# Image self-attention, multi-head attention and a routed expert MLP

A Trainium2 kernel in raw Bass, and a series of changes to it. Each change is traced through the code, then its result is given.

The kernel runs four phases in raw Bass: `conv_phase` (per-image attention and the projections for the heads), `head_phase` (32 heads of softmax attention), `output_phase` (projection, norm and routing) and `expert_phase` (39 tiles of 128 tokens through selected experts). Each phase opens one `nc.Block()` with a separate instruction stream per engine, and explicit semaphores order those streams. Heads pass through the DRAM scratch `qk_scr` and `v_scr` into four slots of `stk` and `vh`; `Heads.load` fills a slot and counts its DMAs on `stack_in[s]`. The first two slots are loaded while the conv phase is still running, so that the tensor engine can begin the score maxima of head 0 there. In the expert phase the sync queue pads `xs_scr`, then reads tile starts from `start_i` and expert numbers from `texp_i` to address its loads.

## The inputs

The reference program's inputs, by name, type and shape:

~~~text
x: float32 [4, 256, 32, 32]
L0_conv_wq: float32 [32, 256]
L0_conv_wk: float32 [32, 256]
L0_conv_wv: float32 [256, 256]
L0_conv_gamma: float32 [1]
L1_attn_gn_scale: float32 [256]
L1_attn_gn_bias: float32 [256]
L1_attn_w_qkv: float32 [256, 768]
L1_attn_b_qkv: float32 [768]
L1_attn_w_proj: float32 [256, 256]
L1_attn_b_proj: float32 [256]
L1_ffn_Wr: float32 [256, 8]
L1_ffn_br: float32 [8]
L1_ffn_W1: float32 [8, 256, 1024]
L1_ffn_b1: float32 [8, 1024]
L1_ffn_W2: float32 [8, 1024, 256]
L1_ffn_b2: float32 [8, 256]
~~~

## The kernel

This version passes the check below. Parts that the changes do not touch are left out, as marked.

~~~python
from contextlib import ExitStack
import numpy as np
import concourse.bass as bass
from concourse import mybir
F32 = mybir.dt.float32
F32R = mybir.dt.float32r
I32 = mybir.dt.int32
ALU = mybir.AluOpType
ACT = mybir.ActivationFunctionType
AX = mybir.AxisListType
P = 128
B, C, N = 4, 256, 1024
CT = C // P
NB = N // P
HALF = 512
D = 32
NH = C // D
HG = P // D
GROUPS = 32
E, H = 8, 1024
KC = H // P
TB = B * NB
TILES = TB + E - 1
REGION = TB * P + P
STACK = 3 * D
ROWS = STACK + 2
LN_EPS, GN_EPS = 1e-5, 1e-5
SCALE = float(1.0 / np.sqrt(D))
RSQRT_SEED = float(0x5F3759DF)
class Steps:
    def __init__(self, eng, sem, base=0):
        self.eng, self.sem, self.base, self.n = eng, sem, base, 0
    def did(self, ins):
        self.n += 1
        ins.then_inc(self.sem, 1)
    def wait(self):
        self.eng.wait_ge(self.sem, self.base + self.n)
def raw(ap):
    return ap.bitcast(F32)
def flat(bank_pair):
    return bank_pair.rearrange("p a n -> p (a n)")
# ... lines 42 to 53 left out
class Phase:
    def __init__(self, nc, ctx, tag):
        self.nc, self.ctx, self.tag = nc, ctx, tag
    def sb(self, name, shape, dt=F32):
        return self.ctx.enter_context(self.nc.sbuf_tensor(self.tag + name, shape, dt))
    def ps(self, name, shape):
        return self.ctx.enter_context(self.nc.psum_tensor(self.tag + name, shape, F32))
    def sems(self, *names):
        got = [self.ctx.enter_context(self.nc.semaphore(self.tag + n)) for n in names]
        return got if len(got) > 1 else got[0]
def over_blocks(row, n):
    return row.rearrange("p (o c) -> p o c", o=1).to_broadcast([P, n, row.shape[-1]])
def layer_norm(nc, st, done, lnt, res, mv, var, rstd, tmp):
    st.did(nc.vector.tensor_scalar(var[:, :], mv[:, :, 1], LN_EPS, None, ALU.add))
    st.wait()
    rsqrt(nc, st, rstd[:, :], var[:, :], tmp[:, :])
    for j in range(NB):
        last = nc.vector.tensor_scalar(lnt[:, j, :], res[:, j, :], mv[:, j, 0:1], rstd[:, j:j + 1],
                                       ALU.subtract, ALU.mult)
    last.then_inc(done, 1)
def moments(nc, st, mv, bst, pause):
    st.wait()
    nc.vector.memset(pause[:, :], 0.0)
    for j in range(NB):
        st.did(nc.vector.bn_aggr(mv[:, j, :], bst[:, j, :]))
def turn(nc, dst, blocks, ident):
    for j in range(NB):
        last = nc.tensor.transpose(dst[:, j // 4, j % 4 * P:(j % 4 + 1) * P], blocks(j), ident[:, :])
    return last
def by_token(nc, dst, src, w, q):
    for j in range(4):
        for t in range(CT):
            last = nc.tensor.matmul(dst[:, j // 2, j % 2 * C:(j % 2 + 1) * C],
                                    src[:, t, (4 * q + j) * P:(4 * q + j + 1) * P], w[:, t, :],
                                    start=(t == 0), stop=(t == CT - 1))
    return last
SLOTS = HG
LEAD = NB + NB // 2
EARLY = 2
STACK_DMAS = 5
class Heads:
    def __init__(self, nc, ctx, memory):
        self.nc, self.memory, sems = nc, memory, Phase(nc, ctx, "s_")
        self.stk, self.vh = [], []
        self.slots(range(EARLY))
        self.nmax = [self.sb(f"nmax{k}", [P, NB, 2]) for k in range(2)]
        self.nmaxes, self.msplit = self.sb("nmaxes", [P, NB]), self.sb("msplit", [P, 2 * NB], F32R)
        self.mrow = self.sb("mrow", [2 * NB, P], F32R)
        self.v_stored = sems.sems("v_stored")
        self.stack_in = [sems.sems(f"stack_in{s}") for s in range(SLOTS)]
        self.maxrow_in = [sems.sems(f"maxrow_in{s}") for s in range(SLOTS)]
        self.pe_max, self.pe_maxt, self.a_mrow = sems.sems("pe_max", "pe_maxt", "a_mrow")
        self.v_max, self.v_mh, self.v_split = sems.sems("v_max", "v_mh", "v_split")
    def sb(self, name, shape, dt=F32):
        return self.memory.enter_context(self.nc.sbuf_tensor("s_" + name, shape, dt, side="right"))
    def slots(self, which):
        for s in which:
            self.stk.append([self.sb(f"stk{s}{k}", [ROWS, N], F32R) for k in "nm"])
            self.vh.append(self.sb(f"vh{s}", [P, NB, D]))
    def loaded(self, sem_of, per, t, j):
        return sem_of[j % SLOTS], (t + j // SLOTS + 1) * per
    def load(self, sp, io, t, j):
        h, s = SLOTS * t + j, j % SLOTS
        q, k = (io["qk_scr"][i, bass.ds(h, 1)].rearrange("o s d n -> (o s d) n") for i in range(2))
        for dst, src in ((self.stk[s][0][0:2 * D, :], q), (self.stk[s][0][2 * D:STACK, :], q[0:D, :]),
                         (self.stk[s][1][0:D, :], k[0:D, :]), (self.stk[s][1][D:STACK, :], k)):
            sp.dma_start(raw(dst), src).then_inc(self.stack_in[s], 16)
        sp.dma_start(self.vh[s][:, :, :],
                     io["v_scr"][bass.ds(h, 1)].rearrange("o p (j d) -> p (o j) d", d=D)).then_inc(self.stack_in[s], 16)
    def maxima(self, pe, ps_m, g, s, nb, first=False):
        n_st, m_st = self.stk[s]
        for half in range(2):
            if not first:
                pe.wait_ge(self.v_max, 2 * g + half - 1)
            self.nc.tensor.matmul(ps_m[:, half, :], n_st[0:STACK, nb * P:(nb + 1) * P],
                                  m_st[0:STACK, half * HALF:(half + 1) * HALF], start=True, stop=True).then_inc(self.pe_max, 1)
    def block_max(self, dve, ps_m, g, k, nb):
        for half in range(2):
            dve.wait_ge(self.pe_max, 2 * g + half + 1)
            self.nc.vector.tensor_reduce(self.nmax[k][:, nb, half:half + 1], ps_m[:, half, :], AX.X, ALU.max,
                                         negate=True).then_inc(self.v_max, 1)
    def split_max(self, dve, t, j, first=False):
        h, nm, msplit = SLOTS * t + j, self.nmax[j % 2], self.msplit
        dve.wait_ge(self.v_max, 2 * NB * (h + 1))
        if not first:
            dve.wait_ge(self.pe_maxt, h)
        self.nc.vector.tensor_tensor(self.nmaxes[:, :], nm[:, :, 0], nm[:, :, 1], ALU.min).then_inc(self.v_mh, 1)
        dve.wait_ge(self.v_mh, 2 * h + 1)
        self.nc.vector.tensor_copy(msplit[:, 0:NB], self.nmaxes[:, :]).then_inc(self.v_mh, 1)
        dve.wait_ge(self.v_mh, 2 * h + 2)
        self.nc.vector.tensor_tensor(msplit[:, NB:2 * NB], self.nmaxes[:, :], raw(msplit[:, 0:NB]),
                                     ALU.subtract).then_inc(self.v_split, 1)
    def max_turn(self, pe, dst, ident, t, j):
        pe.wait_ge(self.v_split, SLOTS * t + j + 1)
        self.nc.tensor.transpose(dst[0:2 * NB, 0:P], raw(self.msplit[:, :]), ident[:, :]).then_inc(self.pe_maxt, 1)
    def next_rows(self, act, src, t, j, first=False):
        act.wait_ge(self.pe_maxt, SLOTS * t + j + 1)
        if not first:
            act.wait_ge(*self.loaded(self.maxrow_in, 32, t, j - 1))
        self.nc.scalar.activation(self.mrow[:, :], src[0:2 * NB, 0:P], ACT.Copy).then_inc(self.a_mrow, 1)
    def max_rows(self, sp, t, j):
        sp.wait_ge(self.a_mrow, SLOTS * t + j + 1)
        for part in range(2):
            sp.dma_start(raw(self.stk[j % SLOTS][0][STACK + part:STACK + part + 1, :]),
                         raw(self.mrow[part * NB:(part + 1) * NB, :])).then_inc(self.maxrow_in[j % SLOTS], 16)
def conv_phase(nc, io, keep, hd):
    with ExitStack() as ctx:
# ... lines 161 to 169 left out
        h_c = sb("h_c", [P, CT, N])
        vhead = keep["res0"][:, :, :].rearrange("p j c -> p (j c)").rearrange("p (h j d) -> p h j d", h=NH, j=NB)
        val = [sb(f"val{k}", [P, NB, C + 1]) for k in range(2)]
        stk = [[sb(f"stk{k}{x}", [ROWS, N], F32R) for x in "nm"] for k in range(2)]
        expd = sb("expd", [P, NB, N])
        hi0, lo0 = sb("conv_hi", [2 * D, N], F32R), sb("conv_lo", [2 * D, N], F32R)
# ... lines 176 to 201 left out
        PIECES = 4
        HEAD_BLOCKS = (2, 2, 2, 1, 1, 1, 1, 1, 1)
# ... lines 204 to 214 left out
        with nc.Block() as block:
            @block.sync
            def _(sp):
                def image_in(b):
                    sp.dma_start(x_c[:, :, :], io["x_c"][b].rearrange("(t p) n -> p t n", p=P)).then_inc(xc_in, 16)
                def stacks(b):
                    sp.wait_ge(v_lo0, b + 1)
                    if b >= 2:
                        sp.wait_ge(pe_exp, NB * (b - 1))
                    n_st, m_st = stk[b % 2]
                    q_hi, q_lo, k_hi, k_lo = hi0[0:D, :], lo0[0:D, :], hi0[D:2 * D, :], lo0[D:2 * D, :]
                    for st, parts in ((n_st, (k_hi, k_lo, k_hi)), (m_st, (q_hi, q_hi, q_lo))):
                        for r, part in enumerate(parts):
                            sp.dma_start(raw(st[r * D:(r + 1) * D, :]), raw(part)).then_inc(stack_in, 16)
                def max_rows(b):
                    sp.wait_ge(a_mrow, b + 1)
                    for part in range(2):
                        sp.dma_start(raw(stk[b % 2][0][STACK + part:STACK + part + 1, :]),
                                     raw(mrow[part * NB:(part + 1) * NB, :])).then_inc(maxrow_in, 16)
                def next_image(b):
                    if b < B:
                        sp.wait_ge(pe_v0, PIECES * b)
                        image_in(b)
                def heads_out(b):
                    for it in range(4):
                        g, k = it // 2, it % 2
                        if b == B - 1 and it == 3:
                            hd.max_rows(sp, 0, 0)
                        sp.wait_ge(v_lo, 4 * b + it + 1)
                        for part, s in enumerate((hi, lo)):
                            sp.dma_start(io["qk_scr"][k, b * NH + g * HG:b * NH + (g + 1) * HG, part], raw(s[it][:, :])).then_inc(spilled, 16)
                    if b + 2 < B:
                        max_rows(b + 2)
                    sp.wait_ge(v_v1, 2 * b + 2)
                    sp.dma_start(io["v_scr"][b * NH:(b + 1) * NH].rearrange("h p x -> p h x"),
                                 vhead[:, :, :, :].rearrange("p h j d -> p h (j d)")).then_inc(v_stored, 16)
                sp.dma_start(w_qk0[:, :, :], io["w_qk0"].rearrange("(t p) m -> p t m", p=P)).then_inc(qk0_in, 16)
                for half, arrived in enumerate((xc_half_in, xc_in)):
                    cols = slice(half * HALF, (half + 1) * HALF)
                    sp.dma_start(x_c[:, :, cols], io["x_c"][0, :, cols].rearrange("(t p) n -> p t n", p=P)).then_inc(arrived, 16)
                sp.dma_start(w_v0[:, :, :], io["w_v0"].rearrange("(t p) m -> p t m", p=P)).then_inc(v0_in, 16)
                for dst, src in consts:
                    sp.dma_start(dst, src).then_inc(consts_in, 16)
                stacks(0)
                next_image(1)
                max_rows(0)
                stacks(1)
                next_image(2)
                for b in range(B):
                    if b == 2:
                        sp.wait_ge(spilled, 128)
                        sp.wait_ge(v_stored, 16)
                        for j in range(EARLY):
                            hd.load(sp, io, 0, j)
                    if b:
                        heads_out(b - 1)
                    else:
# ... lines 272 to 276 left out
                for k in range(2):
                    sp.wait_ge(r_stored[k], 16 * B // 2)
                sp.wait_ge(spilled, 16 * 8 * B)
            @block.gpsimd
            def _(pool):
                def image_in(b):
                    pool.dma_start(x_t[b % 2][:, :, :], io["x_t"][b].rearrange("(j p) c -> p j c", p=P)).then_inc(xt_in[b % 2], 16)
# ... lines 284 to 299 left out
            def _(act):
                def project(b):
                    act.wait_ge(pe_qk0, b + 1)
                    if b:
                        act.wait_ge(stack_in, 96 * b)
                    nc.scalar.activation(hi0[:, :], flat(ps_m[0:2 * D]), ACT.Copy).then_inc(a_hi0, 1)
                def values_piece(b, n):
                    act.wait_ge(pe_v0, PIECES * b + n + 1)
                    if b >= 2:
                        act.wait_ge(pe_pv0, NB * (b - 1))
                    nc.scalar.activation(val[b % 2][:, 2 * n:2 * n + 2, 0:C],
                                         ps_v[:, n % 2, :].rearrange("p (j c) -> p j c", c=C), ACT.Copy).then_inc(a_v0, 1)
                def max_rows(b):
                    act.wait_ge(pe_maxt, b + 1)
                    if b:
                        act.wait_ge(maxrow_in, 32 * b)
                    nc.scalar.activation(mrow[:, :], turned_max, ACT.Copy).then_inc(a_mrow, 1)
                def exponentials(b, after):
                    for m in range(NB):
                        act.wait_ge(pe_exp, b * NB + m + 1)
                        if b:
                            act.wait_ge(pe_pv0, NB * b)
                        nc.scalar.activation(expd[:, m, :], flat(ps_e[m % 2]), ACT.Exp).then_inc(a_exp, 1)
                        if after and 1 <= m <= PIECES:
                            values_piece(b + 1, m - 1)
                def heads_in(b):
# ... lines 326 to 331 left out
                    for it in range(4):
                        if b == B - 1 and it == 3:
                            hd.next_rows(act, ps_v[:, 0, :], 0, 0, first=True)
                        act.wait_ge(pe_qk1, 4 * b + it + 1)
                        if b:
                            act.wait_ge(spilled, 128 * b)
                        nc.scalar.activation(hi[it][:, :], flat(ps_e[it % 2]), ACT.Identity,
                                             bias=b_qk1[:, it:it + 1]).then_inc(a_hi, 1)
                project(0)
                for n in range(PIECES):
# ... lines 342 to 353 left out
            def _(pe):
# ... lines 355 to 382 left out
                def maxima(b, nb):
                    n_st, m_st = stk[b % 2]
                    if nb == 0:
                        pe.wait_ge(stack_in, 96 * b + 96)
                    for half in range(2):
                        if b + nb:
                            pe.wait_ge(v_max, 2 * (b * NB + nb) + half - 1)
                        nc.tensor.matmul(ps_m[:, half, :], n_st[0:STACK, nb * P:(nb + 1) * P],
                                         m_st[0:STACK, half * HALF:(half + 1) * HALF], start=True, stop=True).then_inc(pe_max, 1)
                def max_turn(b):
                    pe.wait_ge(v_split, b + 1)
                    if b == 0:
                        pe.wait_ge(a_v0, PIECES)
                    else:
                        pe.wait_ge(v_res0, NB * b - 1)
                    nc.tensor.transpose(turned_max, raw(msplit[:, :]), ident[:, :]).then_inc(pe_maxt, 1)
                def scores(b, m):
                    n_st, m_st = stk[b % 2]
# ... lines 401 to 424 left out
                def norms(b, part):
# ... lines 426 to 429 left out
                    else:
# ... lines 431 to 436 left out
                        pe.wait_ge(v_sums, 2 * b + part)
                def heads_qk(b, it):
                    pe.wait_ge(a_h, 2 * b + 2)
                    if it >= 2:
                        pe.wait_ge(v_lo, 4 * b + it - 1)
                    for half in range(2):
                        for t in range(CT):
# ... lines 444 to 447 left out
                def heads_v(b, q):
                    pe.wait_ge(v_lo, 4 * b + 3 + q)
                    by_token(nc, ps_e[q], h_c, w_v1, q).then_inc(pe_v1, 1)
# ... lines 451 to 487 left out
                for i, (part, n) in enumerate(last_image):
                    part(B - 1, n)
                    first = sum(HEAD_BLOCKS[:i])
                    for g in range(first, first + HEAD_BLOCKS[i]):
                        if g % NB == 0:
                            pe.wait_ge(*hd.loaded(hd.stack_in, 16 * STACK_DMAS, 0, g // NB))
                        if g == 0:
                            pe.wait_ge(v_max, 2 * NB * B)
# ... lines 496 to 500 left out
            def _(dve):
# ... lines 502 to 508 left out
                def project(b):
                    dve.wait_ge(a_hi0, b + 1)
                    nc.vector.tensor_tensor(lo0[:, :], flat(ps_m[0:2 * D]), raw(hi0[:, :]), ALU.subtract).then_inc(v_lo0, 1)
                def block_max(b, nb):
                    for half in range(2):
                        dve.wait_ge(pe_max, 2 * (b * NB + nb) + half + 1)
                        nc.vector.tensor_reduce(nmax[b % 2][:, nb, half:half + 1], ps_m[:, half, :], AX.X, ALU.max,
                                                negate=True).then_inc(v_max, 1)
                def split_max(b):
# ... lines 518 to 524 left out
                    dve.wait_ge(v_mh, 2 * b + 2)
                    nc.vector.tensor_tensor(msplit[:, NB:2 * NB], nmaxes[:, :], raw(msplit[:, 0:NB]), ALU.subtract).then_inc(v_split, 1)
                def residual(b, j):
                    if j == 0:
# ... lines 529 to 540 left out
                def first_norm(b):
                    moments(nc, st, mv, bst, pause)
                    st.wait()
                    if b:
                        dve.wait_ge(g_res, 2 * b - 1)
                    layer_norm(nc, st, v_ln, lnt, res[b % 2], mv, var, rstd, tmp)
                def norms(b, part):
# ... lines 548 to 566 left out
                    else:
# ... lines 568 to 575 left out
                        nc.vector.tensor_tensor(gab[:, 1, :], gnw[:, :, 1], tmp[:, 0:CT], ALU.subtract).then_inc(v_gab, 1)
                def heads_qk(b, it):
                    dve.wait_ge(a_hi, 4 * b + it + 1)
                    nc.vector.scalar_tensor_tensor(lo[it][:, :], flat(ps_e[it % 2]), b_qk1[:, it:it + 1],
                                                   raw(hi[it][:, :]), ALU.add, ALU.subtract).then_inc(v_lo, 1)
                def heads_v(b, q):
                    dve.wait_ge(pe_v1, 2 * b + q + 1)
                    if b:
                        dve.wait_ge(v_stored, 16 * b)
                    nc.vector.tensor_tensor(vhead[:, :, 4 * q:4 * q + 4, :].rearrange("p h j d -> p j h d"),
                                            flat(ps_e[q]).rearrange("p (j h d) -> p j h d", h=NH, d=D),
                                            b_v1[:, :].rearrange("p (o h d) -> p o h d", o=1, d=D).to_broadcast([P, 4, NH, D]),
                                            ALU.add).then_inc(v_v1, 1)
# ... lines 589 to 624 left out
def head_phase(nc, io, keep, sems, hd):
    with ExitStack() as ctx:
        ph = Phase(nc, ctx, "h_")
        sb, ps, sem = ph.sb, ph.ps, ph.sems
        HEADS = B * NH
        LAG = 2
        RING = 4
# ... lines 632 to 651 left out
        def stream(eng, head):
            head(0, 0, first=True)
            with eng.Fori(0, HEADS // SLOTS - 1) as t:
                for j in range(1, SLOTS + 1):
                    head(t, j)
            for j in range(1, SLOTS):
                head(HEADS // SLOTS - 1, j, left=SLOTS - 1 - j)
        with nc.Block() as block:
            @block.sync
            def _(sp):
                for k, tile in enumerate((ones, spare_ones)):
                    sp.dma_start(tile[:, :], io["allones"][:, 0:D]).then_inc(out_stored[k], 16)
                def store(t, j):
                    h = SLOTS * t + j
                    sp.wait_ge(v_norm, h + 1)
                    sp.dma_start(io["o_scr"][bass.ds(t + j // HG, 1), :, :, j % HG * D:(j % HG + 1) * D].rearrange("o p j d -> p (o j) d"),
                                 outh[j % 2][:, :, :]).then_inc(out_stored[j % 2], 16)
# ... lines 669 to 678 left out
                for j in range(EARLY, SLOTS):
                    hd.load(sp, io, 0, j)
                sp.wait_ge(hd.v_stored, 16 * B)
                stream(sp, head)
                for dst, src in consts:
                    sp.dma_start(dst, src).then_inc(sems["consts_in"], 16)
                vals_load(sp, io, keep, sems, 0)
                res_load(sp, io, keep, sems, 0)
                store(HEADS // SLOTS - 1, SLOTS - 1)
            @block.gpsimd
            def _(pool):
                for s in range(EARLY, SLOTS):
                    nc.gpsimd.memset(raw(stk[s][1][STACK:ROWS, :]), 1.0).then_inc(g_set, 1)
                    pool.wait_ge(g_set, s - EARLY + 1)
                nc.gpsimd.memset(padding[:, 0:C], 0.0).then_inc(g_zero, 1)
# ... lines 694 to 702 left out
                def outputs(t, j):
                    h = SLOTS * t + j
                    act.wait_ge(pe_pv, NB * h + NB)
                    act.wait_ge(pe_ot, h + 1)
                    nc.scalar.activation(osum[:, :], ps_o[j % 2][:, :], ACT.Copy).then_inc(a_o, 1)
# ... lines 708 to 721 left out
            def _(pe):
                nc.tensor.transpose(ps_o[1][:, 0:P], ident[:, :], ident[:, :]).then_inc(pe_ot, 1)
                def scores(s, m):
                    n_st, m_st = stk[s]
                    for half in range(2):
                        last = nc.tensor.matmul(ps_e[m % 2][:, half, :], m_st[:, m * P:(m + 1) * P],
                                                n_st[:, half * HALF:(half + 1) * HALF], start=True, stop=True)
                    last.then_inc(pe_exp, 1)
                def outputs(t, j):
                    pe.wait_ge(a_o, SLOTS * t + j + 1)
                    for q in range(4):
                        last = nc.tensor.transpose(ps_o[j % 2][:, q * P:(q + 1) * P], osum[:, q * P:(q + 1) * P], ident[:, :])
                    last.then_inc(pe_ot, 1)
                def values(s, k, m):
                    for half in range(2):
                        for kind, w in enumerate((vh[s][:, m, :], ones[:, :])):
                            c = (2 * half + kind) * D
                            mm = nc.tensor.matmul(ps_o[k][c:c + D, :], w, expd[:, m % RING, half * HALF:(half + 1) * HALF],
                                                  start=(m == 0), stop=(m == NB - 1))
                    mm.then_inc(pe_pv, 1)
                def head(t, j, first=False, left=SLOTS):
                    h = SLOTS * t + j
                    for i in range(NB):
# ... lines 745 to 750 left out
                        if left >= ahead:
                            if i == NB // 2:
                                if first:
                                    pe.wait_ge(g_set, SLOTS - EARLY)
                                pe.wait_ge(*hd.loaded(stack_in, 16 * STACK_DMAS, t, j + 2))
                            hd.maxima(pe, ps_m, NB * h + LEAD + i, (j + ahead) % SLOTS, (i + NB // 2) % NB)
                        if first and i == LAG:
# ... lines 758 to 798 left out
def vals_load(sp, io, keep, sems, b):
    sp.dma_start(keep["vals_t"][:, :, :, :], io["o_scr"][b * CT:(b + 1) * CT].rearrange("t p j c -> p t j c")).then_inc(sems["vals_in"], 16)
def res_load(sp, io, keep, sems, b):
    sp.dma_start(keep[f"res{b % 2}"][:, :, :], io["r_scr"][b].rearrange("(j p) c -> p j c", p=P)).then_inc(sems[f"res_in{b % 2}"], 16)
TABLE_CONSTS = (("expert_no", [P, E]), ("region", [P, E]), ("steps128", [P, TB]), ("tile_no", [P, TILES]))
def rows_out(pool, io, keep, sems, b):
    done = sems["last_scattered" if b == B - 1 else "scattered"]
    for i in range(b * NB, (b + 1) * NB):
        pool.indirect_dma_start(io["xs_scr"][:, :], bass.IndirectOffsetOnAxis(ap=keep["pos"][:, i:i + 1], axis=0),
                                keep["lnt"][:, i, :], None).then_inc(done, 16)
def output_phase(nc, io, keep, sems):
    with ExitStack() as ctx:
# ... lines 811 to 836 left out
        with nc.Block() as block:
            @block.sync
            def _(sp):
                res_load(sp, io, keep, sems, 1)
                sp.dma_start(token_id[:, :], io["token_id"]).then_inc(ids_in, 16)
                for dst, name in ((before[:, :], "before"), (allones[:, :], "allones"), (expert_rev[:, :], "expert_rev"),
                                  (prior[:, 0, :], "region")):
                    sp.dma_start(dst, io[name]).then_inc(region_in, 16)
                for name, _ in TABLE_CONSTS:
                    sp.dma_start(keep[name][:, :], io[name]).then_inc(sems["table_in"], 16)
# ... lines 847 to 860 left out
            def _(pool):
                pool.wait_ge(ids_in, 16)
                nc.gpsimd.tensor_copy(lnt[:, :, C].bitcast(I32), token_id[:, :]).then_inc(g_ids, 1)
                pool.wait_ge(g_ids, 1)
                for b in range(B - 1):
                    pool.wait_ge(sems["v_pos"], b + 1)
                    rows_out(pool, io, keep, sems, b)
            @block.scalar
            def _(act):
                def outputs(b):
# ... lines 871 to 875 left out
                    if b + 1 == B - 1:
                        for k in range(2):
                            act.wait_ge(sems[f"o_stored{k}"], 16 * (B * NH // 2 + 1))
                    if b + 1 < B:
                        vals_load(act, io, keep, sems, b + 1)
# ... lines 881 to 894 left out
                def turn_vals(b):
                    pe.wait_ge(vals_in, 16 * b + 16)
                    if b:
                        pe.wait_ge(v_res1, 2 * b)
                    for t in range(CT):
                        turn(nc, ps_v[t], lambda j: vals_t[:, t, j, :], ident).then_inc(pe_vt, 1)
                def project(b, q):
                    pe.wait_ge(a_vt, CT * b + CT)
                    by_token(nc, ps_v[q], vals_c, w_pr, q).then_inc(pe_pr, 1)
# ... lines 904 to 923 left out
                def count(b):
                    oh = onehot[:, :, :].rearrange("p t e -> p (t e)")
                    pe.wait_ge(v_onehot, b + 1)
                    for n, w in enumerate((before, allones)):
                        last = nc.tensor.matmul(ps_k[:, n, :, :].rearrange("p t e -> p (t e)"), w[:, :], oh, start=True, stop=True)
                    last.then_inc(pe_count, 1)
# ... lines 930 to 953 left out
                def step(ins):
                    st.did(ins)
                    st.wait()
# ... lines 957 to 999 left out
def expert_phase(nc, io, keep, sems):
    with ExitStack() as ctx:
        def sb(name, shape, dt=F32):
            return ctx.enter_context(nc.sbuf_tensor(name, shape, dt))
        def ps(name, shape):
            return ctx.enter_context(nc.psum_tensor(name, shape, F32))
        def sem(name):
            return ctx.enter_context(nc.semaphore(name))
# ... lines 1008 to 1027 left out
        consts_in, bias_in = sems["table_in"], sems["bias_in"]
        scattered, last_scattered = sems["scattered"], sems["last_scattered"]
        xs_in, g_taken = sem("xs_in"), sem("g_taken")
        t_in, out_stored, g_ids = sem("t_in"), sem("out_stored"), sem("g_ids")
        g_pause, padded = sem("g_pause"), sem("padded")
        v_step, v_pad, v_start = sem("v_step2"), sem("v_pad"), sem("v_start")
        w1_in = [sem(f"w1_in{k}") for k in range(2)]
        v_experts, v_xs, v_biased, v_rows, v_ys = sem("v_experts"), sem("v_xs"), sem("v_biased"), sem("v_rows"), sem("v_ys")
        pe_xs, pe_hid, pe_ys = sem("pe_xs"), sem("pe_hid"), sem("pe_ys")
        a_gelu = sem("a_gelu")
        all_consts = 16 * len(TABLE_CONSTS)
        def tiles(eng, tile):
            tile(0, first=True)
            with eng.Fori(0, (TILES - 3) // 2) as p:
                tile(2 * p + 1, parity=1)
                tile(2 * p + 2)
            tile(TILES - 2, parity=1, ahead=False)
            tile(TILES - 1, next_tile=False, ahead=False)
        with nc.Block() as block:
            @block.sync
            def _(sp):
                sp.wait_ge(v_pad, 1)
                for e in range(E):
                    row = sp.value_load(pad_pos[0:1, e:e + 1], min_val=0, max_val=E * REGION - P)
                    sp.dma_start(io["xs_scr"][bass.ds(row, P), :], keep["padding"][:, :]).then_inc(padded, 16)
                sp.wait_ge(padded, 16 * E)
                sp.wait_ge(scattered, 16 * (TB - NB))
                sp.wait_ge(v_start, 1)
                def load(i):
                    row = sp.value_load(start_i[0:1, bass.ds(i, 1)], min_val=0, max_val=E * REGION - P)
                    sp.dma_start(xs[:, :], io["xs_scr"][bass.ds(row, P), :]).then_inc(xs_in, 16)
                def weights(i, k, first=False):
                    e = sp.value_load(texp_i[0:1, bass.ds(i, 1)], min_val=0, max_val=E - 1)
                    if not first:
                        sp.wait_ge(pe_hid, i - 1)
                    sp.dma_start(w1_now[k], io["w1"][bass.ds(e, 1)].rearrange("o (t p) m -> p (o t) m", p=P)).then_inc(w1_in[k], 16)
                def tokens(i):
                    sp.wait_ge(pe_xs, i)
                    sp.wait_ge(g_taken, i)
                    load(i)
                weights(0, 0, first=True)
                weights(1, 1, first=True)
                sp.wait_ge(last_scattered, 16 * NB)
                load(0)
                tokens(1)
                with sp.Fori(0, (TILES - 3) // 2) as p:
                    for k in range(2):
                        tokens(2 * p + 2 + k)
                        weights(2 * p + 2 + k, k)
                tokens(TILES - 1)
                weights(TILES - 1, 0)
            @block.gpsimd
            def _(pool):
                nc.gpsimd.memset(pause[:, :], 0.0).then_inc(g_pause, 1)
                pool.wait_ge(sems["v_pos"], B)
                rows_out(pool, io, keep, sems, B - 1)
                pool.wait_ge(g_pause, 1)
                pool.wait_ge(sems["zeroed"], 16)
                def hold(n):
                    nc.gpsimd.tensor_tensor(pause[:, n:n + 1], pause[:, 0:1], pause[:, 0:1], ALU.add)
                def gather():
                    pool.indirect_dma_start(t_rows[:, :], None, io["t_scr"][:, :],
                                            bass.IndirectOffsetOnAxis(ap=id_in[:, :], axis=0)).then_inc(t_in, 16)
                def scatter():
                    pool.indirect_dma_start(io["out"][:, :], bass.IndirectOffsetOnAxis(ap=id_out[:, :], axis=0),
                                            ys[:, :], None).then_inc(out_stored, 16)
                def take(i):
                    pool.wait_ge(xs_in, 16 * i + 16)
                    hold(3)
                    nc.gpsimd.tensor_copy(ids[:, bass.ds(i, 1)], xs[:, C:C + 1].bitcast(I32)).then_inc(g_taken, 1)
                    pool.wait_ge(g_taken, i + 1)
                    hold(4)
                def results(i, last=False):
                    pool.wait_ge(v_ys, i + 1)
                    hold(1)
                    nc.gpsimd.tensor_copy(id_out[:, :], ids[:, bass.ds(i, 1)]).then_inc(g_ids, 1)
                    if not last:
                        nc.gpsimd.tensor_copy(id_in[:, :], ids[:, bass.ds(i + 1, 1)]).then_inc(g_ids, 1)
                    pool.wait_ge(g_ids, 2 * i + 2 + (not last))
                    hold(2)
                    scatter()
                    if not last:
                        gather()
                def done(i, last=False):
                    pool.wait_ge(out_stored, 16 * i + 16)
                    if not last:
                        pool.wait_ge(t_in, 16 * i + 32)
# ... lines 1115 to 1129 left out
            def _(dve):
                st = Steps(dve, v_step)
                def step(ins):
                    st.did(ins)
                    st.wait()
# ... lines 1135 to 1153 left out
                step(nc.vector.tensor_scalar(texp[:, :], texp[:, :], float(E - 1), None, ALU.min))
                nc.vector.tensor_copy(texp_i[:, :], texp[:, :]).then_inc(v_experts, 1)
                step(nc.vector.tensor_tensor(tiled[:, :, :], over_e(tile_no[:, :], TILES), over_t(base[c][:, :], TILES), ALU.subtract))
                step(nc.vector.tensor_scalar(end[:, :], ntile[:, :], -1.0, 0.0, ALU.add, ALU.max))
# ... lines 1158 to 1161 left out
                step(nc.vector.tensor_reduce(start[:, :], tiled[:, :, :], AX.X, ALU.add))
                nc.vector.tensor_copy(start_i[:, :], start[:, :]).then_inc(v_start, 1)
                def expert(i):
                    return dve.value_load(texp_i[0:1, bass.ds(i, 1)], min_val=0, max_val=E - 1)
                def biased(i, k):
                    e = expert(i)
                    dve.wait_ge(pe_hid, i + 1)
                    blocks = flat(ps_h[k]).rearrange("p (k n) -> p k n", n=P)
                    nc.vector.tensor_tensor(blocks, blocks,
                                            b1_t[:, bass.ds(e, 1), :].rearrange("p o (k n) -> p (o k) n", n=1).to_broadcast([P, KC, P]),
                                            ALU.add).then_inc(v_biased, 1)
                def tokens(i):
                    dve.wait_ge(pe_xs, i + 1)
                    nc.vector.tensor_copy(xs_c[:, :, :], ps_x[:, 0:C].rearrange("p (t n) -> p t n", t=CT)).then_inc(v_xs, 1)
# ... lines 1176 to 1185 left out
                def tile(i, parity=0, first=False, next_tile=True, ahead=True):
                    if next_tile:
                        biased(i + 1, 1 - parity)
                    if ahead:
                        tokens(i + 2)
                    result(i, first)
                dve.wait_ge(v_experts, 1)
                dve.wait_ge(bias_in, 32)
                tokens(0)
# ... lines 1195 to 1198 left out
            def _(pe):
                pe.wait_ge(consts_in, all_consts)
                pe.wait_ge(sems["w_in"], 16 * E)
                def tokens(i):
                    pe.wait_ge(xs_in, 16 * i + 16)
                    for t in range(CT):
                        last = nc.tensor.transpose(ps_x[:, t * P:(t + 1) * P], xs[:, t * P:(t + 1) * P], ident[:, :])
                    last.then_inc(pe_xs, 1)
# ... lines 1207 to 1216 left out
                def second_layer(i, k, first=False):
                    e = pe.value_load(texp_i[0:1, bass.ds(i, 1)], min_val=0, max_val=E - 1)
                    if not first:
                        pe.wait_ge(v_ys, i)
                    pe.wait_ge(a_gelu, i + 1)
                    for c in range(KC):
                        last = nc.tensor.matmul(ps_y[:, 0:C], hid_t[k][:, c, :],
                                                w2[:, bass.ds(e, 1), c, :].rearrange("p o n -> p (o n)"),
                                                start=(c == 0), stop=(c == KC - 1))
                    last.then_inc(pe_ys, 1)
                def tile(i, parity=0, nth=1, first=False, next_tile=True, ahead=True):
                    if next_tile:
                        first_layer(i + 1, 1 - parity, nth, first)
                    if ahead:
                        tokens(i + 2)
                    second_layer(i, parity, first)
                tokens(0)
                pe.wait_ge(v_experts, 1)
                first_layer(0, 0, 1, first=True)
                tokens(1)
                tile(0, first=True)
                with pe.Fori(0, (TILES - 3) // 2) as p:
                    tile(2 * p + 1, parity=1, nth=p + 2)
                    tile(2 * p + 2, nth=p + 2)
                tile(TILES - 2, parity=1, nth=TILES // 2 + 1, ahead=False)
                tile(TILES - 1, next_tile=False, ahead=False)
            @block.scalar
            def _(act):
                def gelu(i, k, first=False):
                    act.wait_ge(v_biased, i + 1)
                    if not first:
                        act.wait_ge(pe_ys, i - 1)
                    nc.scalar.activation(hid_t[k].rearrange("p k n -> p (k n)"), flat(ps_h[k]), ACT.Gelu).then_inc(a_gelu, 1)
                def tile(i, parity=0, first=False, next_tile=True, ahead=True):
                    if next_tile:
                        gelu(i + 1, 1 - parity, first)
                gelu(0, 0, first=True)
                tiles(act, tile)
def program(nc, io):
    for n, shape in (("qk_scr", [2, B * NH, 2, D, N]),
                     ("v_scr", [B * NH, P, NB * D]), ("o_scr", [B * CT, P, NB, P]),
                     ("r_scr", [B, N, C]), ("t_scr", [B * N + P, C]), ("xs_scr", [E * REGION, C + 1])):
        io[n] = nc.dram_tensor(n, shape, F32, kind="Internal").ap()
    with ExitStack() as ctx:
        def kept(names):
            return {n: ctx.enter_context(nc.sbuf_tensor(n, shape, F32)) for n, shape in names}
        keep = kept((("ident", [P, P]), ("res0", [P, NB, C])))
        during_heads = ctx.enter_context(ExitStack())
        heads = Heads(nc, ctx, during_heads)
        conv_phase(nc, io, keep, heads)
        sems = {n: ctx.enter_context(nc.semaphore(n)) for n in (
            "zeroed", "w_in", "scattered", "last_scattered", "v_pos", "consts_in", "vals_in", "res_in0", "res_in1",
            "table_in", "bias_in", "o_stored0", "o_stored1")}
        keep.update(kept((("w2", [P, E, KC, C]), ("padding", [P, C + 1]),
                           ("outh0", [P, NB, D]), ("outh1", [P, NB, D]))))
        keep.update(kept((("b_rt", [P, E]), ("w_pr", [P, CT, C]), ("w_rt", [P, CT, E]),
                          ("vals_t", [P, CT, NB, P]))))
        head_phase(nc, io, keep, sems, heads)
        during_heads.close()
        keep.update(kept((("lnt", [P, TB, C + 1]), ("prior", [P, TB + 1, E]),
                           ("b1_t", [P, E, KC])) + TABLE_CONSTS))
        keep["pos"] = ctx.enter_context(nc.sbuf_tensor("pos", [P, TB], I32))
        output_phase(nc, io, keep, sems)
        expert_phase(nc, io, keep, sems)
def kernel(**inputs):
# ... lines 1282 to 1286 left out
    get = lambda n: _np.asarray(inputs[n])
    wqkv = get("L1_attn_w_qkv").reshape(C, NH, 3, D)
    bqkv = get("L1_attn_b_qkv").reshape(NH, 3, D)
    part = _np.arange(P)
    f = _np.float32
    arrays = {
        "x_c": x, "x_t": x.transpose(0, 2, 1),
        "w_qk0": _np.concatenate([get("L0_conv_wq"), get("L0_conv_wk")]).T, "w_v0": get("L0_conv_wv").T,
        "gamma": get("L0_conv_gamma"),
        "w_qk1": wqkv[:, :, 0:2].reshape(C, 2, HG, 2, D).transpose(0, 1, 3, 2, 4).reshape(C, 4, P),
        "b_qk1": bqkv[:, 0:2].reshape(2, HG, 2, D).transpose(0, 2, 1, 3).reshape(4, P).T,
        "w_v1": wqkv[:, :, 2].reshape(C, C), "b_v1": bqkv[:, 2].reshape(C),
        "gnw": _np.stack([get("L1_attn_gn_scale").reshape(CT, P), get("L1_attn_gn_bias").reshape(CT, P)], -1).transpose(1, 0, 2),
# ... lines 1300 to 1305 left out
        "expert_rev": _np.tile(_np.arange(E, 0, -1, dtype=f), (P, 1)),
        "expert_no": _np.tile(_np.arange(E, dtype=f), (P, 1)), "region": _np.tile(_np.arange(E, dtype=f) * REGION, (P, 1)),
        "steps128": _np.tile(_np.arange(TB, dtype=f) * P, (P, 1)),
        "token_id": (part[:, None] + P * _np.arange(TB)[None, :]).astype(_np.int32),
        "pad_id": (B * N + part[:, None]).astype(_np.int32),
        "tile_no": _np.tile(_np.arange(TILES, dtype=f), (P, 1)),
# ... lines 1312 to 1314 left out
    for name, a in arrays.items():
        a = _np.ascontiguousarray(a)
        feed[f"in_{name}"] = a
        io[name] = nc.dram_tensor(f"in_{name}", a.shape, _mybir.dt.from_np(a.dtype), kind="ExternalInput").ap()
    io["out"] = nc.dram_tensor("out_tokens", (B * N + P, C), F32, kind="ExternalOutput").ap()
# ... lines 1320 to 1324 left out
~~~

## The check

Each version is built for the chip and then run in the instruction-level simulator with its race detector on. The run must end, and the outputs must be finite and agree with the reference within bounds. A version can fail by a data race (a PSUM bank conflict among them), a semaphore race, a deadlock, NaN or inf, wrong values, a read of memory that it has not written, or a refusal by the build. The simulator fills memory that was never written with NaN and refuses most reads of bytes that still belong to an earlier tile.

## Change 1, to the kernel above

~~~diff
--- before.py
+++ after.py
@@ -90,7 +90,7 @@
 SLOTS = HG
 LEAD = NB + NB // 2
 EARLY = 2
-STACK_DMAS = 5
+STACK_DMAS = 7
 class Heads:
     def __init__(self, nc, ctx, memory):
         self.nc, self.memory, sems = nc, memory, Phase(nc, ctx, "s_")
@@ -114,12 +114,13 @@
         return sem_of[j % SLOTS], (t + j // SLOTS + 1) * per
     def load(self, sp, io, t, j):
         h, s = SLOTS * t + j, j % SLOTS
-        q, k = (io["qk_scr"][i, bass.ds(h, 1)].rearrange("o s d n -> (o s d) n") for i in range(2))
-        for dst, src in ((self.stk[s][0][0:2 * D, :], q), (self.stk[s][0][2 * D:STACK, :], q[0:D, :]),
-                         (self.stk[s][1][0:D, :], k[0:D, :]), (self.stk[s][1][D:STACK, :], k)):
-            sp.dma_start(raw(dst), src).then_inc(self.stack_in[s], 16)
+        q_hi, q_lo, k_hi, k_lo = (io["qk_scr"][i, part, bass.ds(h, 1)].rearrange("o d n -> (o d) n")
+                                  for i in range(2) for part in range(2))
+        for st, parts in zip(self.stk[s], ((q_hi, q_lo, q_hi), (k_hi, k_hi, k_lo))):
+            for r, part in enumerate(parts):
+                sp.dma_start(raw(st[r * D:(r + 1) * D, :]), part).then_inc(self.stack_in[s], 16)
         sp.dma_start(self.vh[s][:, :, :],
-                     io["v_scr"][bass.ds(h, 1)].rearrange("o p (j d) -> p (o j) d", d=D)).then_inc(self.stack_in[s], 16)
+                     io["v_scr"][:, bass.ds(h, 1)].rearrange("p o (j d) -> p (o j) d", d=D)).then_inc(self.stack_in[s], 16)
     def maxima(self, pe, ps_m, g, s, nb, first=False):
         n_st, m_st = self.stk[s]
         for half in range(2):
@@ -242,12 +243,13 @@
                             hd.max_rows(sp, 0, 0)
                         sp.wait_ge(v_lo, 4 * b + it + 1)
                         for part, s in enumerate((hi, lo)):
-                            sp.dma_start(io["qk_scr"][k, b * NH + g * HG:b * NH + (g + 1) * HG, part], raw(s[it][:, :])).then_inc(spilled, 16)
+                            sp.dma_start(io["qk_scr"][k, part, b * NH + g * HG:b * NH + (g + 1) * HG].rearrange("h d n -> (h d) n"),
+                                         raw(s[it][:, :])).then_inc(spilled, 16)
                     if b + 2 < B:
                         max_rows(b + 2)
                     sp.wait_ge(v_v1, 2 * b + 2)
-                    sp.dma_start(io["v_scr"][b * NH:(b + 1) * NH].rearrange("h p x -> p h x"),
-                                 vhead[:, :, :, :].rearrange("p h j d -> p h (j d)")).then_inc(v_stored, 16)
+                    sp.dma_start(io["v_scr"][:, b * NH:(b + 1) * NH].rearrange("p h x -> p (h x)"),
+                                 vhead[:, :, :, :].rearrange("p h j d -> p (h j d)")).then_inc(v_stored, 16)
                 sp.dma_start(w_qk0[:, :, :], io["w_qk0"].rearrange("(t p) m -> p t m", p=P)).then_inc(qk0_in, 16)
                 for half, arrived in enumerate((xc_half_in, xc_in)):
                     cols = slice(half * HALF, (half + 1) * HALF)
@@ -1050,9 +1052,8 @@
                 for e in range(E):
                     row = sp.value_load(pad_pos[0:1, e:e + 1], min_val=0, max_val=E * REGION - P)
                     sp.dma_start(io["xs_scr"][bass.ds(row, P), :], keep["padding"][:, :]).then_inc(padded, 16)
-                sp.wait_ge(padded, 16 * E)
                 sp.wait_ge(scattered, 16 * (TB - NB))
-                sp.wait_ge(v_start, 1)
+                sp.wait_ge(v_experts, 1)
                 def load(i):
                     row = sp.value_load(start_i[0:1, bass.ds(i, 1)], min_val=0, max_val=E * REGION - P)
                     sp.dma_start(xs[:, :], io["xs_scr"][bass.ds(row, P), :]).then_inc(xs_in, 16)
@@ -1066,9 +1067,11 @@
                     sp.wait_ge(g_taken, i)
                     load(i)
                 weights(0, 0, first=True)
+                sp.wait_ge(padded, 16 * E)
+                sp.wait_ge(last_scattered, 16 * NB)
+                sp.wait_ge(v_start, 1)
+                load(0)
                 weights(1, 1, first=True)
-                sp.wait_ge(last_scattered, 16 * NB)
-                load(0)
                 tokens(1)
                 with sp.Fori(0, (TILES - 3) // 2) as p:
                     for k in range(2):
@@ -1253,8 +1256,8 @@
                 gelu(0, 0, first=True)
                 tiles(act, tile)
 def program(nc, io):
-    for n, shape in (("qk_scr", [2, B * NH, 2, D, N]),
-                     ("v_scr", [B * NH, P, NB * D]), ("o_scr", [B * CT, P, NB, P]),
+    for n, shape in (("qk_scr", [2, 2, B * NH, D, N]),
+                     ("v_scr", [P, B * NH, NB * D]), ("o_scr", [B * CT, P, NB, P]),
                      ("r_scr", [B, N, C]), ("t_scr", [B * N + P, C]), ("xs_scr", [E * REGION, C + 1])):
         io[n] = nc.dram_tensor(n, shape, F32, kind="Internal").ap()
     with ExitStack() as ctx:
~~~

The scratch tensors `qk_scr` and `v_scr` get new axis orders, `Heads.load` uses more DMAs with `STACK_DMAS` 7, and the expert phase's sync queue reorders its opening waits and loads. Two things are to be checked: whether `padded`, `v_start` and `v_experts` each cover every later read of `xs_scr`, `start_i` and `texp_i`, and whether `load` increments `stack_in[s]` exactly `STACK_DMAS` times with matching layouts.

The copy into `texp_i` increments `v_experts`, and `sp.wait_ge(v_experts, 1)` stands before `weights(0, 0, first=True)`, the sync queue's first reader of `texp_i`. The copy into `start_i` increments `v_start`, and `sp.wait_ge(v_start, 1)` stands before `load(0)`, the first reader of `start_i`. The eight padding DMAs add 8 * 16 = 128 to `padded`, exactly `16 * E`. The scatters add 24 * 16 = 384 to `scattered` and 8 * 16 = 128 to `last_scattered`. All three are waited for in full before `load(0)`, and every later `load` follows on the same sequencer, so each read is covered.

`load` issues two stacks of three DMAs and one for `vh`: seven, or 112, which is `16 * STACK_DMAS`. The generator runs `part` inside `i`, so the names unpack as `q_hi, q_lo, k_hi, k_lo`. `heads_out` writes `[k, part, ...]` with 4 heads of 32 rows filling 128 partitions, and `load` reads `[i, part, bass.ds(h, 1)]`. `v_scr` is written and read with partitions first, the head second and `(j d)` last. Counts and layouts agree.

Verdict: it passes the check.

Result: the version passed the check.

## Change 2, on top of change 1

~~~diff
--- before.py
+++ after.py
@@ -1052,8 +1052,9 @@
                 for e in range(E):
                     row = sp.value_load(pad_pos[0:1, e:e + 1], min_val=0, max_val=E * REGION - P)
                     sp.dma_start(io["xs_scr"][bass.ds(row, P), :], keep["padding"][:, :]).then_inc(padded, 16)
+                sp.wait_ge(padded, 16 * E)
                 sp.wait_ge(scattered, 16 * (TB - NB))
-                sp.wait_ge(v_experts, 1)
+                sp.wait_ge(v_start, 1)
                 def load(i):
                     row = sp.value_load(start_i[0:1, bass.ds(i, 1)], min_val=0, max_val=E * REGION - P)
                     sp.dma_start(xs[:, :], io["xs_scr"][bass.ds(row, P), :]).then_inc(xs_in, 16)
~~~

The expert phase's sync queue again waits for `padded` and `v_start` before its first loads, no longer waits on `v_experts`, and keeps the later waits. Two things are to be checked: whether `v_start` reaching 1 guarantees that `texp_i` is written before `weights(0, 0, first=True)` reads it, and whether the repeated waits on `padded` and `v_start` can always be met.

The vector stream copies into `texp_i` with `.then_inc(v_experts, 1)`. After it come the steps that write `tiled`, `end` and `start`, each awaited through `st.wait()`, and then the copy into `start_i` with `.then_inc(v_start, 1)`. The Trainium skill's PSUM page says that the vector queue is strict FIFO, and its VectorE page says, for a read on the same engine, that one intervening vector op removes a stale read; here several stand behind the copy, and each one's completion is awaited. The unchanged kernel orders the same sync-queue read by `v_start` alone, and it passes. When `v_start` reads 1, `texp_i` has therefore been written, and `weights(0, 0, first=True)` comes after that wait.

The first `sp.wait_ge(padded, 16 * E)` asks for 128. Eight padding DMAs stand ahead of it on the same queue, each adding 16, so it needs nothing later. `v_start` is raised before the vector stream's `tokens(0)` and `biased`, the consumers of the sync queue's work, and the printed steps before it wait only on the vector stream's own semaphore.

No printed line lowers either semaphore, so the second `padded` and `v_start` waits find 128 and 1 already there. `load(0)` still follows the full `last_scattered` wait.

Verdict: it passes the check.

Result: the version passed the check.

## Change 3, on top of change 1

~~~diff
--- before.py
+++ after.py
@@ -1067,11 +1067,9 @@
                     sp.wait_ge(g_taken, i)
                     load(i)
                 weights(0, 0, first=True)
-                sp.wait_ge(padded, 16 * E)
+                weights(1, 1, first=True)
                 sp.wait_ge(last_scattered, 16 * NB)
-                sp.wait_ge(v_start, 1)
                 load(0)
-                weights(1, 1, first=True)
                 tokens(1)
                 with sp.Fori(0, (TILES - 3) // 2) as p:
                     for k in range(2):
~~~

The expert phase's sync queue drops its waits on `padded` and `v_start` and issues `weights(1, 1, first=True)` before `load(0)`. Two things are to be checked: whether `start_i` is ordered before the `value_load` in `load(0)` by the waits that remain, and whether the `padding` writes to `xs_scr` have landed before any `load` reads those rows.

The vector stream copies `texp_i` with `.then_inc(v_experts, 1)` first. The steps for `tiled`, `end` and `start` follow, and only then the copy into `start_i` with `.then_inc(v_start, 1)`. On the sync queue the waits left before `load(0)` are `v_pad`, `scattered`, `v_experts` and `last_scattered`. `v_experts` reaches 1 before `start` is even computed. `last_scattered` counts the pool queue's eight scatters, which wait for `v_pos`, a per-image count that the copy into `start_i` does not raise. The line that raises `v_pad` is left out, but the queue reads `pad_pos` right after that wait, so `v_pad` stands for `pad_pos`.

All four waits can therefore pass while the copy into `start_i` is pending. The `value_load` of `start_i[0:1, bass.ds(i, 1)]` in `load(0)` is then an unordered read against the vector write, and it can take a row number that has not been computed.

The padding is a second fault. Eight DMAs write `xs_scr` on the sync queue, and no wait for `padded` remains there. The Trainium skill's DMA page says that sharing a queue does not order a dependent DMA. This one is met later, because `value_load` comes before the `dma_start` that reads `xs_scr`.

Verdict: it fails with a data race.

Result: the version failed with a data race.

~~~text
RaceCondition: Single-core race (core 0)
READ(start_i) without proper synchronization with prior op WRITE(start_i) which is DVE instruction #1383, but this READ is only synchronized with DVE instructions through #1375.
Prior Instruction I-6014 : DVE TensorCopy wait:S[v_step2]>=22 out=[dt.int32@start_i_set:[[39, 128], [1, 39]]] in=[dt.float32@start_set:[[39, 128], [1, 39]]]  update:S[v_start]++1
Current Instruction I-5673 :  SP TensorLoad wait:S[last_scattered]>=128 out=[R[SP_tmp_load_start_i_5672]] in=[dt.int32@start_i_set:[[39, 1], [1, 1]]] 
~~~

## Change 4, to the kernel above

~~~diff
--- before.py
+++ after.py
@@ -90,7 +90,7 @@
 SLOTS = HG
 LEAD = NB + NB // 2
 EARLY = 2
-STACK_DMAS = 5
+STACK_DMAS = 7
 class Heads:
     def __init__(self, nc, ctx, memory):
         self.nc, self.memory, sems = nc, memory, Phase(nc, ctx, "s_")
~~~

The constant `STACK_DMAS` goes from 5 to 7, and `Heads.load` is left as it is. Two things are to be checked: whether the DMAs of one `load` raise `stack_in[s]` by `16 * STACK_DMAS`, and whether every `pe` wait built by `hd.loaded` on `stack_in` can be met without a reload that itself depends on `pe` progress.

`Heads.load` issues four DMAs from its `for dst, src in` tuple and one for `vh`, each with `.then_inc(self.stack_in[s], 16)`. One load raises the semaphore by 5 * 16 = 80. `hd.loaded` with `16 * STACK_DMAS` now asks for (0 + 0 + 1) * 112 = 112 in the first round.

The first such wait is on `pe` in the `last_image` loop at `g == 0`, on `stack_in[0]`. Slot 0 was loaded once, by the sync queue at `b == 2`, and stands at 80, so `pe` needs 32 more from a reload of slot 0.

The sync queue cannot get to a reload. It must first pass `heads_out(B - 1)`, where at `it == 3` `hd.max_rows(sp, 0, 0)` waits for `a_mrow` 1. That comes from `next_rows`, waiting for `pe_maxt` 1; `max_turn` raises it after `v_split` 1; `split_max` raises that after `v_max` 16; `block_max` raises that after the `pe_max` increments of head 0's `maxima`. Those matmuls stand behind the parked `pe` wait, so the circle is closed and nothing in it can advance.

Verdict: it deadlocks.

Result: the version deadlocked.

~~~text
DeadlockException: Deadlock detected!
simulate(): machine quiescent with 17 timeline(s) still parked — deadlock:
  core 0 I-1296: parked on SemWait { wait: SyncWait { sync_type: semaphore, id: 101, ant_name: Some("s_stack_in0"), wait_mode: sem_ge_imm, wait_value: Some(112), wait_reg: None }, receive_overhead_ns: 12 }
  core 0 I-168: parked on SemWait { wait: SyncWait { sync_type: semaphore, id: 155, ant_name: Some("a_v_lo"), wait_mode: sem_ge_imm, wait_value: Some(13), wait_reg: None }, receive_overhead_ns: 0 }
  core 0 I-2203: parked on SemWait { wait: SyncWait { sync_type: semaphore, id: 109, ant_name: Some("s_pe_max"), wait_mode: sem_ge_imm, wait_value: Some(1), wait_reg: None }, receive_overhead_ns: 7 }
[cut]
~~~

## Change 5, on top of change 1

~~~diff
--- before.py
+++ after.py
@@ -90,7 +90,7 @@
 SLOTS = HG
 LEAD = NB + NB // 2
 EARLY = 2
-STACK_DMAS = 7
+STACK_DMAS = 5
 class Heads:
     def __init__(self, nc, ctx, memory):
         self.nc, self.memory, sems = nc, memory, Phase(nc, ctx, "s_")
~~~

The constant `STACK_DMAS` goes from 7 to 5, and `Heads.load` keeps its DMAs as they are. Two things are to be checked: whether a `pe` wait for `16 * STACK_DMAS` on `stack_in[s]` implies that every DMA of that `load` into `stk` and `vh` has landed, and whether the thresholds for later `t` still count whole loads of the slot.

`load` issues seven DMAs for a slot: three into the first stack, three into the second, one into `vh`. Each adds 16, so a full load raises `stack_in[s]` by 112, while `hd.loaded` asks for 80 in the first round. In the head block the sync queue issues `hd.load(sp, io, 0, j)` for slots 2 and 3, and in head 0 `pe` waits for `hd.loaded(stack_in, 16 * STACK_DMAS, t, j + 2)`, which is `stack_in[2]` at 80.

The Trainium skill's DMA page says that one DMA's 16 comes from engines that finish independently and that DMAs sharing a semaphore can fill each other's count. So 80 can be made by the first five DMAs, by the last five, or by a mixture. `pe` may pass while part of `stk[2]`, such as the `k_lo` rows that `maxima` reads, or `vh[2]` is still in flight.

Later thresholds drift further. The second round asks for 160, between 112 and 224. The fourth asks for 320, which three loads (336) already exceed, so it can pass without the fourth load at all.

Verdict: it fails with a semaphore race.

Result: the version failed with a semaphore race.

~~~text
SemaphoreRace: PE (I-2988) waits for semaphore $103 s_stack_in2 >= 80, which can be met by SP (I-2333) (incremented it to 16), SP (I-2334) (incremented it to 32), SP (I-2335) (incremented it to 48), SP (I-2336) (incremented it to 64), SP (I-2337) (incremented it to 80) and also by SP (I-2335) (incremented it to 48), SP (I-2336) (incremented it to 64), SP (I-2337) (incremented it to 80), SP (I-2338) (incremented it to 96), SP (I-2339) (incremented it to 112): on hardware the wait may pass after either.
~~~

## Change 6, to the kernel above

~~~diff
--- before.py
+++ after.py
@@ -1066,9 +1066,11 @@
                     sp.wait_ge(g_taken, i)
                     load(i)
                 weights(0, 0, first=True)
+                sp.wait_ge(padded, 16 * E)
+                sp.wait_ge(last_scattered, 16 * NB)
+                sp.wait_ge(v_start, 1)
+                load(0)
                 weights(1, 1, first=True)
-                sp.wait_ge(last_scattered, 16 * NB)
-                load(0)
                 tokens(1)
                 with sp.Fori(0, (TILES - 3) // 2) as p:
                     for k in range(2):
~~~

In the expert phase's sync queue, `load(0)` and the `last_scattered` wait move ahead of `weights(1, 1, first=True)`, with further waits on `padded` and `v_start` added. Two things are to be checked: whether `last_scattered` can reach `16 * NB` without anything that depends on `weights(1, 1, first=True)`, and whether the added waits on `padded` and `v_start` are already met by the earlier ones.

`last_scattered` is raised by `rows_out(pool, io, keep, sems, B - 1)` on the pool queue: `NB` = 8 indirect DMAs of 16 each, 128 in all, which is `16 * NB`. Ahead of it the pool queue runs a `memset` of `pause` and `pool.wait_ge(sems["v_pos"], B)`, which counts routed images. The scatters read `lnt` and `pos`. None of these touches `w1_now`, `w1_in` or anything that `weights(1, 1, first=True)` produces, so the wait is met with that load still unissued.

The queue has already passed `sp.wait_ge(padded, 16 * E)` and `sp.wait_ge(v_start, 1)` before `weights(0, 0, first=True)`. The eight padding DMAs bring `padded` to 128 and the copy into `start_i` brings `v_start` to 1. No printed line lowers either, so both added waits hold on arrival.

`load(0)` thus still follows the padding, all 32 scatters (384 on `scattered`, 128 on `last_scattered`) and `start_i`. `weights(1, 1, first=True)` writes `w1_now[1]` while `load(0)` writes `xs`; the kernel above already lets these two be in flight together. It still precedes `tokens(1)`, whose `pe_xs` 1 and `g_taken` 1 come from `load(0)`.

Verdict: it passes the check.

Result: the version passed the check.
